# A change to a kernel

A Trainium2 kernel in raw Bass. Each change is traced through the code before it is run; then its result is given, and at the end why.

## The inputs

From the reference program:

~~~python
kernel_name = 'mk_xattn_ffn_d2_seqx_r4_2d2a1c'
~~~

The reference program's inputs, by name, type and shape:

~~~text
x: float32 [8, 256, 256]
ctx_1024: float32 [8, 256, 256]
L0_xattn_igate_w: float32 [8, 768]
L0_xattn_igate_b: float32 [8]
L0_xattn_fgate_w: float32 [8, 768]
L0_xattn_fgate_b: float32 [8]
L0_xattn_norm_w: float32 [256]
L0_ffn_Wg: float32 [256, 32]
L0_ffn_W1: float32 [32, 256, 128]
L0_ffn_W2: float32 [32, 128, 256]
L0_ffn_W3: float32 [32, 256, 128]
L0_ffn_Ws1: float32 [256, 256]
L0_ffn_Ws2: float32 [256, 256]
L0_ffn_Ws3: float32 [256, 256]
L1_xattn_pe: float32 [512, 64]
L1_xattn_W_in: float32 [256, 256]
L1_xattn_b_in: float32 [256]
L1_xattn_g_ln: float32 [256]
L1_xattn_beta_ln: float32 [256]
L1_xattn_Wp1: float32 [64, 320]
L1_xattn_bp1: float32 [320]
L1_xattn_Wp2: float32 [320, 256]
L1_xattn_bp2: float32 [256]
L1_xattn_a: float32 [1]
L1_xattn_g1: float32 [256]
L1_xattn_be1: float32 [256]
L1_xattn_W1a: float32 [256, 512]
L1_xattn_b1a: float32 [512]
L1_xattn_W1b: float32 [512, 256]
L1_xattn_b1b: float32 [256]
L1_xattn_g2: float32 [256]
L1_xattn_be2: float32 [256]
L1_xattn_W2a: float32 [256, 512]
L1_xattn_b2a: float32 [512]
L1_xattn_W2b: float32 [512, 256]
L1_xattn_b2b: float32 [256]
L1_ffn_w_router: float32 [256, 8]
L1_ffn_w_gating: float32 [256, 8]
L1_ffn_w_gate: float32 [8, 256, 1024]
L1_ffn_w_up: float32 [8, 256, 1024]
L1_ffn_w_down: float32 [8, 1024, 256]
~~~

## The kernel

This version passes the check below. Parts that the changes do not touch are left out, as marked.

~~~python
import concourse.bass as bass
from concourse import mybir
from contextlib import ExitStack
F32 = mybir.dt.float32
F32R = mybir.dt.float32r
BF16 = mybir.dt.bfloat16
U32 = mybir.dt.uint32
I32 = mybir.dt.int32
ALU = mybir.AluOpType
ACT = mybir.ActivationFunctionType
AXX = mybir.AxisListType.X
P = 128
B, SEQ, D = 8, 256, 256
NT = B * SEQ // P
# ... lines 15 to 17 left out
E1 = 8
FT = 96
BLK = 512
# ... lines 21 to 23 left out
U_FA, U_FB, U_L1 = 1, 3, 5
N_L1 = 32
TILES = B * SEQ * TOPK // P + E0
PAIRS = TILES // 2
EW = 3 * D
# ... lines 29 to 32 left out
PLAIN = 32
M_FA = 4
M_L1 = M_FA + 8
FIRST = 8
BLOCKS = (("A", 0), ("A", 1), ("B", 0), ("A", 2), ("B", 1), ("A", 3), ("B", 2), ("B", 3))
TURNS = (("A", 0), ("A", 1), ("B", 0), ("A", 2), ("B", 1), ("A", 3), ("L", 0), ("B", 2), ("B", 3), ("L", 1), ("L", 2), ("L", 3))
YG = 6
def build(nc, dram, out_d):
    ctx = ExitStack()
    with ctx:
        base = (nc.sbuf_base + 63) // 64 * 64
        ctx.enter_context(nc.sbuf_tensor("arena", [P, ARENA], mybir.dt.uint8))
        top = [base]
        start, end = {}, {}
        def at(name, shape, dt=F32, off=None):
            n = 2 if dt == BF16 else 4
            for s in shape[1:]:
                n *= s
            n = (n + 63) // 64 * 64
            if off is None:
                off = top[0]
                top[0] += n
            start[name], end[name] = off, off + n
            return nc.alloc_sbuf_tensor_at(name, shape, dt, offset=off)
# ... lines 57 to 59 left out
        xn = at("xn", [P, NT, D])
        xTH = at("xTH", [P, 2, NT * P], F32R)
        xTL = at("xTL", [P, 2, NT * P], F32R)
# ... lines 63 to 70 left out
        ident = at("ident", [P, P])
        bcv = at("bcv", [P, 7, D])
        cols = at("cols", [P, 19])
        sc0 = at("sc0", [P, NT, E0])
        sc1 = at("sc1", [P, NT, E0])
        sc2 = at("sc2", [P, NT, E0])
        sc3 = at("sc3", [P, NT, E0])
        selm = at("selm", [P, NT, E0], BF16)
        cw2 = at("cw2", [P, NT, 16])
        st = at("st", [P, NT, 6])
        mv = at("mv", [P, NT, 2])
# ... lines 82 to 85 left out
        sm = at("sm", [P, NT, 2])
        sm2 = at("sm2", [P, NT])
# ... lines 88 to 100 left out
        words = at("words", [1, PAIRS + 4], I32)
        ptab = at("ptab", [1, E0], I32)
        zcol = at("zcol", [P, 1])
        tri = at("tri", [P, 2, P], BF16)
        wg0 = at("wg0", [P, 2, E0])
        wg0H = at("wg0H", [P, 2, E0], F32R)
        wg0L = at("wg0L", [P, 2, E0], F32R)
        wg1 = at("wg1", [P, 2, 16])
        wg1H = at("wg1H", [P, 2, 16], F32R)
        wg1L = at("wg1L", [P, 2, 16], F32R)
        vext = at("vext", [P, NT, NH, DH + 1])
        maskT = at("maskT", [P, 384], BF16)
        idb = at("idb", [P, P], BF16)
        gwt = at("gwt", [P, 6, 16])
        gbias = at("gbias", [P, 1])
# ... lines 116 to 125 left out
        eS = at("eS", [P, 3, EW])
# ... lines 127 to 150 left out
        fH = at("fH", [P, 2, 2, BLK], F32R, start["eS"])
        fL0 = at("fL0", [P, 2, BLK], F32R, end["xnL"])
        fL1 = at("fL1", [P, 2, BLK], F32R, start["sg"])
        bT = at("bT", [P, 2, D], F32R, start["bcv"])
        oT = at("oT", [P, P], F32R, start["tri"])
        bf = at("bf", [P, 2, D], F32R, start["sc1"])
        bh = at("bh", [P, 2, D], F32, start["sc3"])
        vA = at("vA", [P, 2, NT], F32, start["sc2"])
# ... lines 159 to 166 stand in the diff
        xl = at("xl", [P, 4, 2, D], F32, start["ya"])
        yo = at("yo", [P, 4, 2, D], F32, end["xl"])
# ... lines 169 to 171 left out
        rh = at("rh", [P, 2, 2, P], F32, end["rs_"])
        cmpt = at("cmpt", [1, TILES, E0], F32, start["dcw"])
# ... lines 174 to 179 stand in the diff
        zn = at("zn", [P, B, 2, D], F32, start["ya"])
        Zs = at("Zs", [P, 2, 4, 512], F32, start["wS"])
# ... lines 182 to 203 left out
        ps = ctx.enter_context(nc.psum_tensor("ps", [P, 8, 512], F32))
        def sem(name):
            return ctx.enter_context(nc.semaphore(name))
# ... lines 207 to 222 left out
        id2_done = sem("id2_done")
# ... lines 224 to 265 left out
        xT_copied = sem("xT_copied")
        xT_high = sem("xT_high")
        xT_low = sem("xT_low")
# ... lines 269 to 271 left out
        logits_done = sem("logits_done")
        shifted_done = sem("shifted_done")
        exp_done = sem("exp_done")
        chosen_done = sem("chosen_done")
        counts_done = sem("counts_done")
# ... lines 277 to 286 stand in the diff
        residual_added = sem("residual_added")
        xs_d = nc.dram_tensor("slots_in", (TILES * P, D), F32, kind="Internal").ap()
# ... lines 289 to 322 left out
        evac_done = sem("evac_done")
        block = ctx.enter_context(nc.Block())
# ... lines 325 to 334 left out
        def f32(ap):
            return ap.bitcast(F32)
# ... lines 337 to 343 left out
        def _(sp):
            xv = dram["x"].rearrange("b (h p) d -> p (b h) d", p=P)
            cv = dram["ctx"].rearrange("b (h p) d -> p (b h) d", p=P)
            sp.dma_start(ident[:, :], dram["ident"]).then_inc(const_loaded, 16)
            sp.dma_start(x[:, :, :], xv).then_inc(x_loaded, 16)
            sp.dma_start(cx[:, :, :], cv).then_inc(ctx_loaded, 16)
            for t, n in ((gwt, "gw"), (gbias, "gbias"), (maskT, "maskT"), (bcv, "bcv"), (cols, "cols"), (iot, "iot"), (tilen, "tilen"),
                         (tri, "tri"), (wg0, "wg0"), (wg1, "wg1"), (alog, "alog"), (nl, "nl")):
                sp.dma_start(t[tuple(slice(None) for _ in t.shape)], dram[n]).then_inc(const_loaded, 16)
# ... lines 353 to 388 left out
        def _(dve):
            steps = [0]
            def link(ins):
                steps[0] += 1
                ins.then_inc(dve_step, 1)
                dve.wait_ge(dve_step, steps[0])
# ... lines 395 to 564 left out
            def bc(ap, k):
                return ap.unsqueeze(2).to_broadcast([P, NT, k])
# ... lines 567 to 674 left out
            dve.wait_ge(evac_done, 4 * M_FA)
            def tile_low(q, b):
                dve.wait_ge(tT_high, q + 1)
                wait(dve, tU_done, q - 1)
                dve.tensor_tensor(hL[:, b, :], ps[:, b, :], f32(hH[:, b, :]), ALU.subtract).then_inc(tT_low, 1)
# ... lines 680 to 684 left out
            def hidden_low(q, b):
                dve.wait_ge(tH_high, q + 1)
                wait(dve, tile_done, pairs_done(q - 1))
                dve.tensor_tensor(rhL[:, b, :, :], ps[:, 4 + b, 0:D].rearrange("p (t c) -> p t c", t=2), f32(rhH[:, b, :, :]),
                                  ALU.subtract).then_inc(tH_low, 1)
# ... lines 690 to 715 left out
            def turn(kind, g):
                return TURNS.index((kind, g))
            def combine(n):
                dve.wait_ge(gathered[n % YG], 64 * (n // YG + 1))
                for k in range(TOPK):
                    last = dve.scalar_tensor_tensor(x[:, n, :], slot_rows(n)[:, k, :], wk[:, n, k:k + 1], x[:, n, :], ALU.mult, ALU.add)
# ... lines 722 to 728 stand in the diff
                statistics(ya if kind == "B" else x, g)
                for n in range(4 * g, 4 * g + 4):
# ... lines 731 to 754 stand in the diff
                dve.wait_ge(silu_done, n + 1)
                dve.tensor_tensor(hL[:, n % 2, :], hF[:, n % 2, :], f32(hH[:, n % 2, :]), ALU.subtract).then_inc(h_low, 1)
            def block_out(kind, g):
                pos = BLOCKS.index((kind, g))
# ... lines 759 to 761 left out
                for t in range(4):
                    n = 4 * g + t
                    acc = ps[:, 4 + 2 * (pos % 2) + t // 2, (t % 2) * D:(t % 2 + 1) * D]
                    if kind == "A":
                        dve.scalar_tensor_tensor(ya[:, n, :], x[:, n, :], scl[:, 0, n:n + 1], acc, ALU.mult, ALU.add).then_inc(evac_done, 1)
                    else:
                        dve.tensor_tensor(x[:, n, :], acc, x[:, n, :], ALU.add).then_inc(evac_done, 1)
                dve.wait_ge(evac_done, 4 * (M_FA + pos + 1))
            def gated(g):
                for n in range(4 * g, 4 * g + 4):
                    dve.scalar_tensor_tensor(ya[:, n, :], ya[:, n, :], ofs[:, 0, n:n + 1], dcw[:, n, :], ALU.add, ALU.mult).then_inc(block_added, 1)
                dve.wait_ge(block_added, 4 * g + 4)
            def weight_low(kind, i):
                raw, high, low, gain = {"A": (rawA[:, i, :, :], blocks(wH, 1 - i, True), blocks(wL, 1 - i, True), 0),
                                        "B": (blocks(wS, 1 - i, True), fH[:, i, :, :], (fL0, fL1)[i], 4)}[kind]
                dve.wait_ge(w_high, 1 + 2 * "AB".index(kind) + i + 1)
# ... lines 778 to 780 left out
                dve.tensor_tensor(low[:, 1, :], raw[:, 1, :], f32(high[:, 1, :]), ALU.subtract).then_inc(w_low, 1)
# ... lines 782 to 785 left out
            dve.tensor_tensor(oT[:, :], ident[:, 0:1].to_broadcast([P, P]), ident[:, 1:2].to_broadcast([P, P]), ALU.add).then_inc(bias_ready, 1)
# ... lines 787 to 793 left out
            dve.wait_ge(bias_moved, 1)
# ... lines 795 to 801 stand in the diff
            combine(5)
            ffn_low("A", 0, 0)
            combine(6)
# ... lines 805 to 817 stand in the diff
            combine(8)
            ffn_low("A", 1, 2)
            ffn_low("A", 1, 3)
            turned_low("B", 0)
            combine(9)
            block_out("A", 1)
            ffn_low("B", 0, 0)
# ... lines 825 to 838 stand in the diff
            combine(13)
            block_out("B", 0)
            ffn_low("A", 2, 2)
            ffn_low("A", 2, 3)
            turned_low("B", 1)
            combine(14)
# ... lines 845 to 911 stand in the diff
                dve.wait_ge(silu_done, n + 1)
                dve.tensor_tensor(hF[:, b, :], sg[:, b, :], ps[:, 2 + b, :], ALU.mult).then_inc(mul_done, 1)
                dve.wait_ge(mul_done, n + 1 - PLAIN)
                wait(dve, down_done, n - 1)
                dve.tensor_copy(hH[:, b, :], hF[:, b, :]).then_inc(h_high, 1)
            def expert_low(it, local):
                n, b = it * 16 + (8 * U_L1 + local), local % 2
                dve.wait_ge(h_high, n + 1 - PLAIN)
                dve.tensor_tensor(hL[:, b, :], hF[:, b, :], f32(hH[:, b, :]), ALU.subtract).then_inc(h_low, 1)
            def mixed(it, pair, half):
                m = it * 8 + (M_L1 + pair)
                dve.wait_ge(down_done, it * 16 + (8 * U_L1 + 2 * pair + 2))
                wait(dve, evac_done, m * 4 - 12)
                for t in (2 * half, 2 * half + 1):
                    tile = pair % 4 * 4 + t
                    acc = ps[:, 4 + 2 * (pair % 2) + t // 2, (t % 2) * D:(t % 2) * D + D]
                    dve.scalar_tensor_tensor(x[:, tile, :], acc, cw2[:, tile, bass.ds(it, 1)], x[:, tile, :],
                                             ALU.mult, ALU.add).then_inc(evac_done, 1)
            def body(it, first=False):
                for local in range(16):
                    expert_step(it, local)
                    if local >= 3:
                        mixed(it, (local - 3) // 2, (local - 3) % 2)
# ... lines 935 to 940 stand in the diff
            for part in range(13, 16):
                mixed(N_L1 // 2 - 1, part // 2, part % 2)
        @block.scalar
        def _(act):
# ... lines 945 to 953 left out
            def mix_copy(j, dst):
                act.wait_ge(mixT_done, j + 1)
                act.activation(dst, ps[:, j % 4, :], ACT.Identity).then_inc(mixT_copied, 1)
# ... lines 957 to 963 left out
            act.activation(rg[:, :], ps[:, 4, 0:256], ACT.Identity, bias=gbias[:, :]).then_inc(gates_copied, 1)
            act.wait_ge(negabs_done, 1)
            act.activation(r2[64:, :], r1[64:, :], ACT.Exp).then_inc(softplus_done, 1)
# ... lines 967 to 973 left out
            act.activation(eE[:, :, :], rT[:, :, 64:128], ACT.Exp).then_inc(rowsT_copied, 1)
# ... lines 975 to 979 left out
            for i in range(B * NH):
# ... lines 981 to 983 left out
                act.activation(Dm[:, i % 2, 256:384], ps[:, 2 + i % 2, 256:384], ACT.Exp, bias=aT[:, 1, i:i + 1]).then_inc(decay_done, 1)
# ... lines 985 to 990 left out
            act.activation(rstd[:, :, :, :], rstd[:, :, :, :], ACT.Exp, scale=-0.5).then_inc(head_rstd, 1)
            act.activation(ea[:, :], alog[:, :], ACT.Exp).then_inc(window_done, 1)
            act.wait_ge(window_done, 1)
            act.activation(wnd[:, :], nl[:, :], ACT.Exp, scale=ea[:, :]).then_inc(window_done, 1)
# ... lines 995 to 1018 left out
            def copy_logits(q, width):
                for g in range(4):
                    act.wait_ge(logitsT_done, 4 * q + g + 1)
                    act.activation(lgT[0:width, g * 512:(g + 1) * 512], ps[0:width, 4 + g, :], ACT.Copy).then_inc(logitsT_copied, 1)
            def split_high(u, slot, loaded, plain=False):
                act.wait_ge(stage_loaded[slot], loaded)
                wait(act, down_done, (u - 1) * 8)
                act.activation(blocks(wH, slot, plain), blocks(wS, slot, plain), ACT.Copy).then_inc(w_high, 1)
            def silu(n, b, muls):
                wait(act, mul_done, n - 1 - muls)
                act.wait_ge(up_done, n + 1)
                act.activation(sg[:, b, :], ps[:, b, :], ACT.Silu).then_inc(silu_done, 1)
# ... lines 1031 to 1084 left out
            act.wait_ge(evac_done, 4 * M_FA)
# ... lines 1086 to 1110 left out
            def normalise(kind, g):
                src, dst = {"A": (x, xnA), "B": (ya, xnB), "L": (x, xnL)}[kind]
                j = 1 + "ABL".index(kind)
                act.wait_ge(scaled[kind], g + 1)
                if g:
                    act.wait_ge(xT_done, 8 + 2 * TURNS.index((kind, g - 1)) + 2)
                for t in range(4):
# ... lines 1118 to 1128 stand in the diff
                act.wait_ge(up_done, n + 1)
                wait_low(act, n - 1)
                act.activation(hF[:, n % 2, :], ps[:, n % 2, :], ACT.Silu, bias=cb[:, col:col + 1])
                act.wait_ge(down_done, n - 1)
                act.activation(hH[:, n % 2, :], ps[:, n % 2, :], ACT.Silu, bias=cb[:, col:col + 1]).then_inc(silu_done, 1)
            def weight_high(kind, i):
                raw, high, gain = {"A": (rawA[:, i, :, :], blocks(wH, 1 - i, True), 0),
                                   "B": (blocks(wS, 1 - i, True), fH[:, i, :, :], 4)}[kind]
# ... lines 1137 to 1185 left out
            turned("B", 2)
            ffn_silu("B", 2, 0)
            ffn_silu("B", 2, 1)
            normalise("B", 3)
# ... lines 1190 to 1220 stand in the diff
            def link(ins):
                steps[0] += 1
                ins.then_inc(pool_step, 1)
                pool.wait_ge(pool_step, steps[0])
# ... lines 1225 to 1234 left out
            pool.tensor_tensor(id2[:, :], ident[:, 0:64], ident[:, 64:128], ALU.add).then_inc(id2_done, 1)
            pool.wait_ge(id2_done, 1)
# ... lines 1237 to 1249 left out
            for b in range(B):
# ... lines 1251 to 1253 left out
                pool.tensor_tensor(hc, hN[:, b % 2, :].rearrange("p (g d) -> p g d", d=DH), rows_of(mean[:, b % 2, :, :]),
                                   ALU.subtract).then_inc(head_centred, 1)
# ... lines 1256 to 1263 left out
            def low_parts(r, groups=range(4)):
                for j in range(2 * groups[0], 2 * groups[-1] + 2):
                    g, c = j // 2, j % 2
                    pool.wait_ge(xT_high, 8 * r + j + 1)
                    pool.tensor_tensor(xTL[:, c, g * 512:(g + 1) * 512], tF[:, j % 2, :],
                                       f32(xTH[:, c, g * 512:(g + 1) * 512]), ALU.subtract).then_inc(xT_low, 1)
            def add_bias(r, which, g):
                pool.wait_ge(norm_done, NT * (r + 1) + 4 * g + 4)
                t = ya[:, 4 * g:4 * g + 4, :]
                pool.tensor_tensor(t, t, bcv[:, which:which + 1, :].to_broadcast([P, 4, D]), ALU.add).then_inc(bias_added, 1)
            def split_low(u, slot, plain=False):
                pool.wait_ge(w_high, u + 1)
                pool.tensor_tensor(blocks(wL, slot, plain), blocks(wS, slot, plain), f32(blocks(wH, slot, plain)),
                                   ALU.subtract).then_inc(w_low, 1)
            def low(n, b):
                pool.wait_ge(h_high, n + 1)
                pool.tensor_tensor(hL[:, b, :], hF[:, b, :], f32(hH[:, b, :]), ALU.subtract).then_inc(h_low, 1)
            def split_expert(e):
# ... lines 1282 to 1285 left out
                pool.tensor_tensor(high, eS[:, e % 3, :], zcol[:, :].to_broadcast([P, EW]), ALU.add).then_inc(ew_high, 1)
                pool.wait_ge(ew_high, e + 1)
                pool.tensor_tensor(low_, eS[:, e % 3, :], f32(high), ALU.subtract).then_inc(ew_ready, 1)
            low_parts(0)
            pool.wait_ge(w_high, 1)
            pool.tensor_tensor(sL[:, :], sS[:, :], f32(sH[:, :]), ALU.subtract).then_inc(w_low, 1)
# ... lines 1292 to 1303 left out
            pool.wait_ge(evac_done, 4 * M_FA)
# ... lines 1305 to 1312 left out
            def gather(n):
                wait(pool, combined, n - YG + 1)
                for k in range(TOPK):
# ... lines 1316 to 1359 stand in the diff
                if not last:
                    split_low(it * 2 + (U_L1 + 2), 1)
            with pool.Fori(0, N_L1 // 2 - 1) as it:
                experts(it, False)
# ... lines 1364 to 1369 stand in the diff
                src, g, c = (cx, xn)[j // 8], j % 8 // 2, j % 2
                wait(pe, mixT_copied, j - 3)
                if src is xn:
                    pe.wait_ge(norm_done, 4 * g + 4)
                for t in range(4):
                    last = pe.transpose(ps[:, j % 4, t * P:(t + 1) * P], src[:, 4 * g + t, c * P:(c + 1) * P], ident[:, :])
# ... lines 1376 to 1378 left out
            for b in range(B):
                for k in range(4):
# ... lines 1381 to 1390 stand in the diff
            def scores(i):
# ... lines 1392 to 1402 left out
                pe.matmul(ps[:, 2 + i % 2, 256:384], sel[:, i, :], MHL[:, P:SEQ], start=False, stop=True,
                          skip_group_check=True).then_inc(arg_done, 1)
# ... lines 1405 to 1422 left out
            for k in range(3):
# ... lines 1424 to 1429 stand in the diff
                first = 256 * (lt % 2) + lt // 2
                for k in range(3):
                    rows = P if k < 2 else 64
# ... lines 1433 to 1438 stand in the diff
                    for k in range(2):
# ... lines 1440 to 1445 stand in the diff
                    for k in range(2):
                        last = pe.matmul(ps[:, b, r * D:(r + 1) * D], kT[:, k, b * SEQ + r:(b + 1) * SEQ:2], Win[:, k, :],
# ... lines 1448 to 1453 stand in the diff
                    if j >= 4:
                        pe.wait_ge(xT_copied, 8 * r + j - 3)
                    pe.wait_ge(norm_done, NT * (r + 1) + 4 * g + 4)
                    for t in range(4):
                        last = pe.transpose(ps[:, j % 4, t * P:(t + 1) * P], xn[:, 4 * g + t, c * P:(c + 1) * P], ident[:, :])
                    last.then_inc(xT_done, 1)
            def logits(r, q, gH, gL, width):
                pe.wait_ge(gate_split, 1)
                for g in range(4):
                    pe.wait_ge(xT_low, 8 * r + 2 * g + 2)
                    i = 0
                    for k in range(2):
                        for a, w in ((xTH, gH), (xTL, gH), (xTH, gL)):
                            last = pe.matmul(ps[0:width, 4 + g, :], w[:, k, :], a[:, k, g * 512:(g + 1) * 512],
                                             start=i == 0, stop=i == 5)
                            i += 1
                    last.then_inc(logitsT_done, 1)
                pe.wait_ge(logitsT_copied, 4 * (q + 1))
                for n in range(NT):
                    last = pe.transpose(ps[:, 4, n * width:(n + 1) * width], lgT[0:width, n * P:(n + 1) * P],
                                        ident[0:width, 0:width])
                last.then_inc(logits_done, 1)
# ... lines 1476 to 1493 left out
            def down(n, local, m, slot, pair, opens, closes):
                c, b = local % 2, local % 2
                wait_low(pe, n + 1)
                if opens:
                    wait(pe, evac_done, (m - 1) * 4)
                for t in range(4):
                    o = ps[:, 4 + 2 * pair + t // 2, (t % 2) * D:(t % 2 + 1) * D]
                    col = 2 * BLK + c * D
                    for q, (h, w, s) in enumerate(((hH, wH, sH), (hL, wH, sH), (hH, wL, sL))):
                        last = pe.matmul(o, h[:, b, t * P:(t + 1) * P], piece(w, s, slot, col, D),
                                         start=(opens and t % 2 == 0 and q == 0), stop=(closes and q == 2), skip_group_check=True)
                last.then_inc(down_done, 1)
            transposes(0)
            logits(0, 0, wg0H, wg0L, E0)
            pe.wait_ge(chosen_done, 1)
# ... lines 1509 to 1514 stand in the diff
                    up(i, i, 0, None, 0)
# ... lines 1516 to 1543 left out
            pe.wait_ge(evac_done, 4 * M_FA)
# ... lines 1545 to 1600 left out
            for it in range(PAIRS // 4):
                v = ahead
                for j in range(4):
# ... lines 1604 to 1610 left out
                    hidden_transpose(q, j % 2)
# ... lines 1612 to 1625 stand in the diff
                if c == 0:
                    pe.wait_ge(xT_low, 8 + 2 * TURNS.index((kind, g)) + 2)
# ... lines 1628 to 1640 left out
            def ffn_down(kind, g, c):
# ... lines 1642 to 1644 left out
                if c == 0:
                    pe.wait_ge(evac_done, 4 * (M_FA + pos - 1))
# ... lines 1647 to 1652 left out
                for t in range(4):
# ... lines 1654 to 1656 left out
                    for q, (h, w) in enumerate(((hH, high), (hL, high), (hH, low))):
                        last = pe.matmul(o, h[:, n % 2, t * P:(t + 1) * P], w, start=False, stop=(c == 3 and q == 2),
                                         skip_group_check=True)
# ... lines 1660 to 1670 left out
            def block(kind, g, following, between=None):
                ffn_up(kind, g, 0)
                ffn_up(kind, g, 1)
                if between:
                    turn(*between)
                ffn_up(kind, g, 2)
                ffn_down(kind, g, 0)
                ffn_up(kind, g, 3)
                ffn_down(kind, g, 1)
                if following:
                    turn(*following)
                ffn_down(kind, g, 2)
                ffn_down(kind, g, 3)
            pe.wait_ge(first_loaded, 32)
            column_bias("A", [rawA[:, 0, :, :], rawA[:, 1, :, :]], 2)
# ... lines 1686 to 1707 stand in the diff
                down(it * 16 + (8 * U_L1 + local), local, it * 8 + (M_L1 + local // 2), 1 - local // 8, local // 2 % 2,
                     local % 2 == 0, local % 2 == 1)
            def experts(it, last):
                for local in range(16):
                    if local < 14:
                        expert_up(it, local + 2)
                    elif not last:
                        expert_up(it + 1, local - 14)
# ... lines 1716 to 1723 stand in the diff
    n = 4 * FT
# ... lines 1725 to 1739 left out
    tri = np.stack([(t < s) * 1.0, np.ones((P, P))], 1)
    nl = -np.stack([2 * p, 2 * (p + P), 2 * p + 1, 2 * (p + P) + 1], 1)
    f = np.float32
    return {"ident": np.eye(P).astype(f), "fz": forward(p).astype(f), "fw": fw.astype(f), "gi": gfull.astype(f),
            "maskT": mask, "tri": tri, "nl": nl.astype(f), "iot": np.tile(np.arange(E0), (P, 1)).astype(f),
# ... lines 1745 to 1756 left out
    A = constants(np)
# ... lines 1758 to 1789 left out
    A = {k: np.ascontiguousarray(v) for k, v in A.items()}
# ... lines 1791 to 1795 left out
~~~

## The check

Each version is built for the chip and then run in the instruction-level simulator with its race detector on. The run must end, and the outputs must be finite and agree with the reference within bounds. A version can fail by a data race, a semaphore race, a deadlock, NaN or inf, wrong values, a read of memory that it has not written, or a refusal by the build. The simulator fills memory that was never written with NaN and refuses most reads of bytes that still belong to an earlier tile. The race detector takes semaphore waits and drains, with what follows from them, as order. Queue order serves between TensorE's matmuls and transposes, except in the row-tile case below; on another engine it does not order a compute instruction's write after an earlier compute instruction's read, whatever the distance. It also counts as data races, when nothing orders them, two engines on one PSUM bank and 32-partition quadrant, reads included; two matmuls from different row tiles of one tiling mode into one bank and quadrant; and two Pool instructions in which different Q7 cores both read or both write the same 16 partitions, the cores being counted from each operand's start partition. A wait on an engine's compute instruction covers its earlier compute instructions. Most reads of SBUF or PSUM bytes last written under another tensor's name are refused, padding included.

## Change 1, to the kernel above

~~~diff
--- before.py
+++ after.py
@@ -159,8 +159,8 @@
         scl = at("scl", [P, 4, NT], F32, end["vA"])
         ofs = at("ofs", [P, 4, NT], F32, end["scl"])
         cb = at("cb", [P, 8], F32, end["ofs"])
-        half = at("half", [P, 2, 4], F32, end["cb"])
-        assert end["fH"] <= end["eS"] and end["fL0"] <= end["xn"] and end["half"] <= end["sc2"] and end["oT"] <= end["tri"]
+        u8 = at("u8", [P, 2, 4], F32, end["cb"])
+        assert end["fH"] <= end["eS"] and end["fL0"] <= end["xn"] and end["u8"] <= end["sc2"] and end["oT"] <= end["tri"]
         eHL = at("eHL", [P, RING, 2, EW], F32R, start["wS"])
         assert end["eHL"] <= end["wL"]
         eFlat = eHL[:, :, :, :].rearrange("p r a c -> p (r a c)")
@@ -174,6 +174,8 @@
         upf = at("upf", [1, PAIRS + 4], F32, end["cmpt"])
         downf = at("downf", [1, PAIRS + 4], F32, end["upf"])
         downw = at("downw", [1, PAIRS + 4], I32, end["downf"])
+        wg1HL = at("wg1HL", [P, 2, 2, 16], F32R, start["wg1H"])
+        assert start["wg1L"] == end["wg1H"] and end["wg1HL"] == end["wg1L"]
         lgT = at("lgT", [E0, NT * P], F32, start["vext"])
         yg = at("yg", [P, 4, TOPK, D], F32, start["vext"])
         assert end["yg"] <= end["vext"]
@@ -277,10 +279,8 @@
         cw_done = sem("cw_done")
         bias_ready = sem("bias_ready")
         bias_moved = sem("bias_moved")
-        half_set = sem("half_set")
         columns_ready = sem("columns_ready")
-        spread = {k: sem("spread" + k) for k in "ABL"}
-        rooted = {k: sem("rooted" + k) for k in "ABL"}
+        logits_read = sem("logits_read")
         scaled = {k: sem("scaled" + k) for k in "ABL"}
         normed = {k: sem("normed" + k) for k in "ABL"}
         block_added = sem("block_added")
@@ -722,7 +722,7 @@
                     if k < TOPK - 1:
                         link(last)
                 last.then_inc(combined, 1)
-            def spreads(kind, g):
+            def scales(kind, g):
                 r = slice(4 * g, 4 * g + 4)
                 if kind == "A":
                     dve.wait_ge(combined, 4 * g + 4)
@@ -731,24 +731,25 @@
                     last = dve.bn_aggr(mv[:, n, :], st[:, n, :])
                 link(last)
                 last = dve.tensor_scalar(vA[:, 0, r], mv[:, r, 1], EPS, None, ALU.add)
+                j = 1 + "ABL".index(kind)
+                v, y, u, o = vA[:, 0, r], scl[:, j, r], u8[:, 0, :], ofs[:, j, r]
+                m = mv[:, r, 0]
                 if kind == "A":
                     last = dve.tensor_scalar(vA[:, 1, r], mv[:, r, 1], 1.0 + EPS, EPS * EPS, ALU.mult, ALU.add)
-                last.then_inc(spread[kind], 1)
-                dve.wait_ge(spread[kind], g + 1)
-            def scales(kind, g):
-                r = slice(4 * g, 4 * g + 4)
-                dve.wait_ge(rooted[kind], g + 1)
-                if kind == "A":
-                    dve.scalar_tensor_tensor(ofs[:, 0:2, r], mv[:, r, 0].unsqueeze(1).to_broadcast([P, 2, 4]), -1.0, scl[:, 0:2, r],
-                                             ALU.mult, ALU.mult).then_inc(scaled[kind], 1)
-                else:
-                    j = 1 + "ABL".index(kind)
-                    dve.scalar_tensor_tensor(ofs[:, j, r], mv[:, r, 0], -1.0, scl[:, j, r], ALU.mult, ALU.mult).then_inc(scaled[kind], 1)
+                    v, y, u, o = vA[:, 0:2, r], scl[:, 0:2, r], u8[:, :, :], ofs[:, 0:2, r]
+                    m = m.unsqueeze(1).to_broadcast([P, 2, 4])
+                link(last)
+                link(dve.tensor_scalar(y.bitcast(I32), v.bitcast(I32), -0.5, 1597463007.0, ALU.mult, ALU.add))
+                for _ in range(3):
+                    link(dve.tensor_tensor(u, y, y, ALU.mult))
+                    link(dve.scalar_tensor_tensor(u, u, -0.5, v, ALU.mult, ALU.mult))
+                    link(dve.scalar_tensor_tensor(y, u, 1.5, y, ALU.add, ALU.mult))
+                dve.scalar_tensor_tensor(o, m, -1.0, y, ALU.mult, ALU.mult).then_inc(scaled[kind], 1)
                 dve.wait_ge(scaled[kind], g + 1)
-            def turned_low(kind, g):
+            def turned_low(kind, g, bank=2):
                 for c in range(2):
                     dve.wait_ge(xT_copied, 8 + 2 * turn(kind, g) + c + 1)
-                    dve.tensor_tensor(xTL[:, c, g * 512:(g + 1) * 512], ps[:, 2 + c, :], f32(xTH[:, c, g * 512:(g + 1) * 512]),
+                    dve.tensor_tensor(xTL[:, c, g * 512:(g + 1) * 512], ps[:, bank + c, :], f32(xTH[:, c, g * 512:(g + 1) * 512]),
                                       ALU.subtract).then_inc(xT_low, 1)
             def ffn_low(kind, g, c):
                 n = FIRST + 4 * BLOCKS.index((kind, g)) + c
@@ -795,7 +796,6 @@
             dve.tensor_tensor(cb[:, :], ps[:, 1, 0:8], cols[:, 8:16], ALU.add).then_inc(columns_ready, 1)
             combine(2)
             combine(3)
-            spreads("A", 0)
             scales("A", 0)
             combine(4)
             turned_low("A", 0)
@@ -805,13 +805,11 @@
             ffn_low("A", 0, 1)
             combine(7)
             ffn_low("A", 0, 2)
-            spreads("A", 1)
+            scales("A", 1)
             ffn_low("A", 0, 3)
-            scales("A", 1)
             block_out("A", 0)
             turned_low("A", 1)
             gated(0)
-            spreads("B", 0)
             ffn_low("A", 1, 0)
             scales("B", 0)
             ffn_low("A", 1, 1)
@@ -825,14 +823,12 @@
             combine(10)
             ffn_low("B", 0, 1)
             combine(11)
-            spreads("A", 2)
             ffn_low("B", 0, 2)
             scales("A", 2)
             ffn_low("B", 0, 3)
             gated(1)
-            spreads("B", 1)
+            scales("B", 1)
             turned_low("A", 2)
-            scales("B", 1)
             ffn_low("A", 2, 0)
             combine(12)
             ffn_low("A", 2, 1)
@@ -845,67 +841,70 @@
             block_out("A", 2)
             ffn_low("B", 1, 0)
             combine(15)
-            spreads("A", 3)
             ffn_low("B", 1, 1)
             scales("A", 3)
+            ffn_low("B", 1, 2)
             gated(2)
-            ffn_low("B", 1, 2)
-            spreads("B", 2)
             ffn_low("B", 1, 3)
             scales("B", 2)
             turned_low("A", 3)
-            spreads("L", 0)
+            scales("L", 0)
             block_out("B", 1)
             ffn_low("A", 3, 0)
-            scales("L", 0)
             ffn_low("A", 3, 1)
-            spreads("L", 1)
             turned_low("L", 0)
             ffn_low("A", 3, 2)
             ffn_low("A", 3, 3)
             turned_low("B", 2)
+            scales("L", 1)
             block_out("A", 3)
             ffn_low("B", 2, 0)
             gated(3)
-            spreads("B", 3)
             ffn_low("B", 2, 1)
             scales("B", 3)
             ffn_low("B", 2, 2)
-            scales("L", 1)
             ffn_low("B", 2, 3)
             turned_low("B", 3)
             block_out("B", 2)
             ffn_low("B", 3, 0)
-            spreads("L", 2)
+            scales("L", 2)
             ffn_low("B", 3, 1)
             turned_low("L", 1)
-            scales("L", 2)
             ffn_low("B", 3, 2)
             ffn_low("B", 3, 3)
             turned_low("L", 2)
             block_out("B", 3)
-            spreads("L", 3)
             scales("L", 3)
-            turned_low("L", 3)
-            l1 = ps[:, 4, 0:NT * 16].rearrange("p (n a e) -> p n a e", n=NT, a=2)
-            s1 = sc0[:, :, 0:16].rearrange("p n (a e) -> p n a e", a=2)
-            smb = sm[:, :, :].unsqueeze(3).to_broadcast([P, NT, 2, E1])
-            dve.wait_ge(logits_done, 2)
-            link(dve.tensor_reduce(sm[:, :, :], l1, AXX, ALU.max))
-            link(dve.tensor_tensor(s1, l1, smb, ALU.subtract))
-            dve.tensor_scalar(s1[:, :, 1, :], s1[:, :, 1, :], 10.0, None, ALU.mult).then_inc(shifted_done, 1)
-            dve.wait_ge(exp_done, 2)
-            link(dve.tensor_reduce(sm[:, :, :], s1, AXX, ALU.add))
-            link(dve.reciprocal(sm[:, :, :], sm[:, :, :]))
-            link(dve.tensor_tensor(s1, s1, smb, ALU.mult))
-            link(dve.tensor_tensor(sc1[:, :, 0:8], s1[:, :, 0, :], s1[:, :, 1, :], ALU.mult))
-            link(dve.tensor_reduce(sm2[:, :], sc1[:, :, 0:8], AXX, ALU.add))
-            link(dve.tensor_scalar(sm2[:, :], sm2[:, :], 1e-9, None, ALU.add))
-            link(dve.reciprocal(sm2[:, :], sm2[:, :]))
-            for a in range(2):
-                last = dve.tensor_tensor(cw2[:, :, a:16:2], sc1[:, :, 0:8], bc(sm2[:, :], E1), ALU.mult)
-            last.then_inc(cw_done, 1)
-            dve.wait_ge(cw_done, 1)
+            def router_shift(bank, first, count, order):
+                r = slice(first, first + count)
+                both = ps[:, bank, 0:count * 32].rearrange("p (n h f) -> p n h f", n=count, h=2)
+                s1 = sc0[:, r, 0:16]
+                s1v = s1.rearrange("p n (a e) -> p n a e", a=2)
+                dve.wait_ge(logits_done, 1 + order)
+                link(dve.tensor_copy(s1, both[:, :, 0, :]))
+                dve.tensor_tensor(s1, s1, both[:, :, 1, :], ALU.add).then_inc(logits_read, 1)
+                dve.wait_ge(logits_read, order)
+                link(dve.tensor_reduce(sm[:, r, :], s1v, AXX, ALU.max))
+                link(dve.tensor_tensor(s1v, s1v, sm[:, r, :].unsqueeze(3).to_broadcast([P, count, 2, E1]), ALU.subtract))
+                dve.tensor_scalar(s1v[:, :, 1, :], s1v[:, :, 1, :], 10.0, None, ALU.mult).then_inc(shifted_done, 1)
+            def router_weights(first, count, order):
+                r = slice(first, first + count)
+                s1v = sc0[:, r, 0:16].rearrange("p n (a e) -> p n a e", a=2)
+                s2 = sc1[:, r, 0:8]
+                dve.wait_ge(exp_done, 1 + order)
+                link(dve.tensor_reduce(sm[:, r, :], s1v, AXX, ALU.add))
+                link(dve.reciprocal(sm[:, r, :], sm[:, r, :]))
+                link(dve.tensor_tensor(s1v, s1v, sm[:, r, :].unsqueeze(3).to_broadcast([P, count, 2, E1]), ALU.mult))
+                link(dve.tensor_tensor(s2, s1v[:, :, 0, :], s1v[:, :, 1, :], ALU.mult))
+                link(dve.tensor_reduce(sm2[:, r], s2, AXX, ALU.add))
+                link(dve.tensor_scalar(sm2[:, r], sm2[:, r], 1e-9, None, ALU.add))
+                link(dve.reciprocal(sm2[:, r], sm2[:, r]))
+                for a in range(2):
+                    last = dve.tensor_tensor(cw2[:, r, a:16:2], s2, sm2[:, r].unsqueeze(2).to_broadcast([P, count, E1]), ALU.mult)
+                last.then_inc(cw_done, 1)
+                dve.wait_ge(cw_done, order)
+            router_shift(5, 0, 12, 1)
+            router_weights(0, 12, 1)
             def expert_step(it, local):
                 n, b = it * 16 + (8 * U_L1 + local), local % 2
                 wait_low(dve, n - 1)
@@ -935,6 +934,12 @@
                     elif not first:
                         mixed(it - 1, (local + 13) // 2, (local + 13) % 2)
                     expert_low(it, local)
+                    if first and local == 0:
+                        turned_low("L", 3, bank=6)
+                    if first and local == 1:
+                        router_shift(6, 12, 4, 2)
+                    if first and local == 2:
+                        router_weights(12, 4, 2)
             body(0, first=True)
             with dve.Fori(1, N_L1 // 2) as it:
                 body(it)
@@ -1118,11 +1123,11 @@
                     n = 4 * g + t
                     act.activation(dst[:, t, :], src[:, n, :], ACT.Identity, scale=scl[:, j, n:n + 1],
                                    bias=ofs[:, j, n:n + 1]).then_inc(normed[kind], 1)
-            def turned(kind, g):
+            def turned(kind, g, bank=2):
                 i = TURNS.index((kind, g))
                 for c in range(2):
                     act.wait_ge(xT_done, 8 + 2 * i + c + 1)
-                    act.activation(xTH[:, c, g * 512:(g + 1) * 512], ps[:, 2 + c, :], ACT.Identity).then_inc(xT_copied, 1)
+                    act.activation(xTH[:, c, g * 512:(g + 1) * 512], ps[:, bank + c, :], ACT.Identity).then_inc(xT_copied, 1)
             def ffn_silu(kind, g, c):
                 n = FIRST + 4 * BLOCKS.index((kind, g)) + c
                 col = (0 if kind == "A" else 4) + c
@@ -1190,31 +1195,38 @@
             ffn_silu("B", 2, 2)
             ffn_silu("B", 2, 3)
             turned("B", 3)
+            split_high(U_L1, 1, 16 * (U_L1 // 2))
             normalise("L", 1)
             ffn_silu("B", 3, 0)
             ffn_silu("B", 3, 1)
             turned("L", 1)
             normalise("L", 2)
-            split_high(U_L1, 1, 16 * (U_L1 // 2))
             ffn_silu("B", 3, 2)
             ffn_silu("B", 3, 3)
             turned("L", 2)
             normalise("L", 3)
-            turned("L", 3)
-            copy_logits(1, 16)
-            act.wait_ge(shifted_done, 2)
-            s1 = sc0[:, :, 0:16]
-            act.activation(s1, s1, ACT.Exp).then_inc(exp_done, 1)
-            def experts(it, last):
+            def exponentials(first, count, order):
+                s1 = sc0[:, first:first + count, 0:16]
+                act.wait_ge(shifted_done, 1 + order)
+                act.activation(s1, s1, ACT.Exp).then_inc(exp_done, 1)
+            def expert_silu(it, local, last):
+                silu(it * 16 + (8 * U_L1 + local), local % 2, PLAIN)
+                if local == 2:
+                    split_high(it * 2 + (U_L1 + 1), 0, it * 16 + 16 * (U_L1 // 2 + 1))
+                if local == 10 and not last:
+                    split_high(it * 2 + (U_L1 + 2), 1, it * 16 + 16 * (U_L1 // 2 + 1))
+            exponentials(0, 12, 1)
+            for local in range(16):
+                expert_silu(0, local, False)
+                if local == 1:
+                    turned("L", 3, bank=6)
+                if local == 3:
+                    exponentials(12, 4, 2)
+            with act.Fori(1, N_L1 // 2 - 1) as it:
                 for local in range(16):
-                    silu(it * 16 + (8 * U_L1 + local), local % 2, PLAIN)
-                    if local == 2:
-                        split_high(it * 2 + (U_L1 + 1), 0, it * 16 + 16 * (U_L1 // 2 + 1))
-                    if local == 10 and not last:
-                        split_high(it * 2 + (U_L1 + 2), 1, it * 16 + 16 * (U_L1 // 2 + 1))
-            with act.Fori(0, N_L1 // 2 - 1) as it:
-                experts(it, False)
-            experts(N_L1 // 2 - 1, True)
+                    expert_silu(it, local, False)
+            for local in range(16):
+                expert_silu(N_L1 // 2 - 1, local, True)
         @block.gpsimd
         def _(pool):
             steps = [0]
@@ -1316,44 +1328,16 @@
                     pool.indirect_dma_start(slot_rows(n)[:, k, :], None, ys_d, bass.IndirectOffsetOnAxis(ap=idG[:, n, k:k + 1], axis=0),
                                             bounds_check=TILES * P - 1, oob_is_err=False).then_inc(gathered[n % YG], 16)
             def add_residual(g):
-                pool.wait_ge(block_added, 4 * g + 4)
+                pool.wait_ge(scaled["B"], g + 1)
                 t = x[:, 4 * g:4 * g + 4, :]
                 pool.tensor_tensor(t, t, ya[:, 4 * g:4 * g + 4, :], ALU.add).then_inc(residual_added, 1)
-            def root(kind, g):
-                r = slice(4 * g, 4 * g + 4)
-                pool.wait_ge(spread[kind], g + 1)
-                if kind == "A":
-                    pool.tensor_tensor(scl[:, 0:2, r], vA[:, 0:2, r], half[:, :, :], ALU.pow).then_inc(rooted[kind], 1)
-                else:
-                    pool.tensor_tensor(scl[:, 1 + "ABL".index(kind), r], vA[:, 0, r], half[:, 0, :], ALU.pow).then_inc(rooted[kind], 1)
-            pool.memset(half[:, :, :], -0.5).then_inc(half_set, 1)
-            for n in range(6):
+            for n in range(12):
                 gather(n)
-            pool.wait_ge(half_set, 1)
-            root("A", 0)
-            for n in range(6, 10):
+            add_residual(0)
+            for n in range(12, 16):
                 gather(n)
-            root("A", 1)
-            gather(10)
-            gather(11)
-            root("B", 0)
-            add_residual(0)
-            gather(12)
-            gather(13)
-            root("A", 2)
-            gather(14)
-            gather(15)
-            root("B", 1)
-            add_residual(1)
-            root("A", 3)
-            root("B", 2)
-            add_residual(2)
-            root("L", 0)
-            root("L", 1)
-            root("B", 3)
-            add_residual(3)
-            root("L", 2)
-            root("L", 3)
+            for g in range(1, 4):
+                add_residual(g)
             split_low(U_L1, 1)
             def experts(it, last):
                 split_low(it * 2 + (U_L1 + 1), 0)
@@ -1364,6 +1348,9 @@
             experts(N_L1 // 2 - 1, True)
         @block.tensor
         def _(pe):
+            def spare(bank, count):
+                for _ in range(count):
+                    pe.matmul(ps[:, bank, 0:384], idb[:, :], maskT[:, :], start=True, stop=True)
             pe.wait_ge(const_loaded, 13 * 16)
             pe.wait_ge(ctx_loaded, 16)
             for j in range(16):
@@ -1381,10 +1368,13 @@
                     rhs = (qT, kT)[k // 2][:, k % 2, b * SEQ:(b + 1) * SEQ]
                     last = pe.matmul(ps[:, 4, 0:SEQ], gateW[:, k, b, :], rhs, start=(b == 0 and k == 0), stop=(b == B - 1 and k == 3))
             last.then_inc(gates_done, 1)
+            pe.wait_ge(id2_done, 1)
+            spare(6, 42)
             pe.wait_ge(rows_done, 1)
             for h in range(2):
                 last = pe.transpose(ps[:, 5, h * P:(h + 1) * P], AE[:, h * P:(h + 1) * P], ident[:, :])
             last.then_inc(rowsT_done, 1)
+            spare(6, 10)
             pe.wait_ge(sel_done, 1)
             pe.wait_ge(vext_done, 1)
             pe.wait_ge(rowsT_copied, 1)
@@ -1424,6 +1414,7 @@
                 rows = P if k < 2 else 64
                 last = pe.matmul(ps[0:rows, k, :], Wp1[:, k * P:k * P + rows], peT[:, :], start=True, stop=True)
             last.then_inc(pos1_done, 1)
+            spare(3, 36)
             pe.wait_ge(pos1_silu, 1)
             pe.wait_ge(head_read, B)
             for lt in range(4):
@@ -1433,6 +1424,7 @@
                     last = pe.matmul(ps[:, 4 + lt // 2, (lt % 2) * D:(lt % 2 + 1) * D], h1T[0:rows, k, first:first + 255:2],
                                      Wp2[0:rows, k, :], start=k == 0, stop=k == 2)
             last.then_inc(pos2_done, 1)
+            spare(3, 30)
             pe.wait_ge(filt_done, 1)
             for e in range(2):
                 for f in range(4):
@@ -1440,6 +1432,7 @@
                         last = pe.matmul(ps[0:FT, 2 * e + f // 2, (f % 2) * D:(f % 2 + 1) * D], FW[:, 2 * e + k, f, :],
                                          wf[:, 2 * e + k, :], start=k == 0, stop=k == 1)
             last.then_inc(filtF_done, 1)
+            spare(4, 8)
             pe.wait_ge(filtF_copied, 1)
             for b in range(B):
                 for r in range(2):
@@ -1448,6 +1441,7 @@
                                          start=k == 0, stop=k == 1)
                 last.then_inc(zlin_done, 1)
             pe.wait_ge(zlin_copied, B)
+            spare(5, 220)
             def transposes(r):
                 for j in range(8):
                     g, c = j // 2, j % 2
@@ -1509,6 +1503,7 @@
             rhs = selm[:, :, :].rearrange("p n e -> p (n e)")
             pe.matmul(ps[:, 6, :], tri[:, 0, :], rhs, start=True, stop=True)
             pe.matmul(ps[:, 5, :], tri[:, 1, :], rhs, start=True, stop=True).then_inc(counts_done, 1)
+            spare(7, 80)
             pe.wait_ge(xT_copied, 8)
             for i in range(9):
                 if i < 8:
@@ -1612,14 +1607,15 @@
                     if q:
                         tile_down(q - 1, (j + 1) % 2, v[j])
             tile_down(PAIRS - 1, 1, wrap)
-            def turn(kind, g):
+            def turn(kind, g, idle=0, bank=2):
                 i = TURNS.index((kind, g))
                 src = {"A": xnA, "B": xnB, "L": xnL}[kind]
+                pe.wait_ge(xT_low, 8 + 2 * i)
+                spare(bank, idle)
                 pe.wait_ge(normed[kind], 4 * g + 4)
                 for c in range(2):
-                    pe.wait_ge(xT_low, 8 + 2 * (i - 1) + c + 1 if i else 8)
                     for t in range(4):
-                        last = pe.transpose(ps[:, 2 + c, t * P:(t + 1) * P], src[:, t, c * P:(c + 1) * P], ident[:, :])
+                        last = pe.transpose(ps[:, bank + c, t * P:(t + 1) * P], src[:, t, c * P:(c + 1) * P], ident[:, :])
                     last.then_inc(xT_done, 1)
             def ffn_up(kind, g, c):
                 n = FIRST + 4 * BLOCKS.index((kind, g)) + c
@@ -1686,22 +1682,28 @@
             for i in range(2):
                 pe.wait_ge(stage_loaded[1 - i], 16 + 16 * i)
             column_bias("B", [blocks(wS, 1, True), blocks(wS, 0, True)], 6).then_inc(bias_moved, 1)
-            turn("A", 0)
+            turn("A", 0, 130)
             pe.wait_ge(columns_ready, 1)
             block("A", 0, None)
-            turn("A", 1)
+            turn("A", 1, 16)
             block("A", 1, ("B", 0))
-            block("B", 0, ("A", 2))
+            block("B", 0, ("A", 2, 16))
             block("A", 2, ("B", 1))
             block("B", 1, ("A", 3))
             block("A", 3, ("B", 2), ("L", 0))
             block("B", 2, ("B", 3))
-            block("B", 3, None, ("L", 1))
-            turn("L", 2)
-            turn("L", 3)
-            pe.wait_ge(evac_done, 4 * M_L1)
-            pe.wait_ge(xT_low, 32)
-            logits(3, 1, wg1H, wg1L, 16)
+            block("B", 3, ("L", 2), ("L", 1))
+            def router_logits(bank, first, count):
+                for n in range(first, first + count):
+                    o = ps[:, bank, (n - first) * 32:(n - first) * 32 + 32]
+                    for k in range(2):
+                        pe.matmul(o, xTH[:, k, n * P:(n + 1) * P], wg1HL[:, :, k, :], start=k == 0, stop=False, skip_group_check=True)
+                        last = pe.matmul(o[:, 0:16], xTL[:, k, n * P:(n + 1) * P], wg1H[:, k, :], start=False, stop=k == 1,
+                                         skip_group_check=True)
+                last.then_inc(logits_done, 1)
+            pe.wait_ge(evac_done, 4 * (M_L1 - 1))
+            pe.wait_ge(xT_low, 8 + 2 * len(TURNS) - 2)
+            router_logits(5, 0, 12)
             def expert_up(it, local):
                 up(it * 16 + (8 * U_L1 + local), local, it * 2 + (U_L1 + local // 8), 1 - local // 8, PLAIN)
             def expert_down(it, local):
@@ -1716,8 +1718,25 @@
                     expert_down(it, local)
             expert_up(0, 0)
             expert_up(0, 1)
-            pe.wait_ge(cw_done, 1)
-            with pe.Fori(0, N_L1 // 2 - 1) as it:
+            pe.wait_ge(evac_done, 4 * M_L1)
+            turn("L", 3, bank=6)
+            expert_up(0, 2)
+            pe.wait_ge(logits_read, 1)
+            expert_down(0, 0)
+            expert_up(0, 3)
+            pe.wait_ge(xT_low, 8 + 2 * len(TURNS))
+            router_logits(6, 12, 4)
+            expert_down(0, 1)
+            expert_up(0, 4)
+            pe.wait_ge(logits_read, 2)
+            expert_down(0, 2)
+            for local in range(3, 16):
+                if local < 14:
+                    expert_up(0, local + 2)
+                else:
+                    expert_up(1, local - 14)
+                expert_down(0, local)
+            with pe.Fori(1, N_L1 // 2 - 1) as it:
                 experts(it, False)
             experts(N_L1 // 2 - 1, True)
 def constants(np):
~~~

### Trace

1. Hunks in order.
- `half` is renamed `u8` in the same bytes.
- `wg1HL` [P,2,2,16] F32R is placed at `start["wg1H"]`, with an assert on its span.
- Semaphores `half_set`, `spread*` and `rooted*` go; `logits_read` comes.
- `spreads` and `scales` merge into one DVE routine with an integer-seeded inverse root on `vA`, `scl`, `u8`, `ofs`.
- `turned_low`, `turned` and `turn` gain `bank`.
- The DVE schedule is reordered. The router splits into `router_shift` and `router_weights`, for 12 tiles and then 4, on `sc0`, `sc1`, `sm`, `sm2`, `cw2`.
- `body` gets first-trip extras.
- ACT moves `split_high`, drops `copy_logits(1, 16)`, adds `exponentials`, and peels trip 0.
- Pool drops `root` and waits on `scaled["B"]`.
- PE gains `spare` matmuls on banks 2 to 7, `idle` in `turn`, `router_logits` in banks 5 and 6, and a peeled trip 0.

2. `scales`: is the seed legal and accurate? `link(dve.tensor_scalar(y.bitcast(I32), v.bitcast(I32), -0.5, 1597463007.0, ALU.mult, ALU.add))` converts integers to fp32. The Trainium skill (VectorE) says such integers are exact only below 2^24, so a seed near 1.6e9 minus half the bits is off by tens to hundreds of units in about 8 million per binade. That is relative 1e-5, against the trick's own 3 percent. Three Newton passes, u = y*y, u = -0.5*u*v, y = (u+1.5)*y, take 3e-2 to fp32 rounding. Every step has `link`, so reads see completed writes. For A, `v`, `y`, `u`, `o` are all [P,2,4] and `m` is broadcast to [P,2,4]. The shapes agree.

3. `u8` is first written by `link(dve.tensor_tensor(u, y, y, ALU.mult))` before it is read. No reader of `half` remains in the printed code after `root` goes.

4. Pool: can gathers and residuals block each other? `gather(11)` needs combined 6. `add_residual(0)` needs scaled["B"] 1, which DVE gives after `combine(7)`; `combine(8)` to `combine(11)` use gathers already issued. `gather(12)` to `gather(15)` follow, needed from `combine(12)` on. Then g = 1..3 wait for scaled["B"] 2, 3, 4, in the order DVE produces them. No cycle. The stronger wait also puts the `ya` statistics before the add.

5. Early `split_high(U_L1, 1, ...)`: does it overwrite A weights in `wH`? Its wait is down_done 4*8 = 32. FFN blocks start at 8, and ("A",3) is position 5, ending at 8+24 = 32. The wait covers the last A down. The B high weights are in `fH`, not `wH`.

6. Block ("B",3) with two turns. PE runs up0, up1, turn L1, up2, down0, up3, down1, turn L2, down2, down3. ACT runs normalise L1, silu 0, 1, turned L1, normalise L2, silu 2, 3, turned L2. normalise L2 waits for xT_done 8+18+2 = 28, met by turn L1, and for scaled["L"] 3, which DVE gives after `ffn_low("B", 3, 0)`. turn L2 waits for xT_low 8+20 = 28, met by `turned_low("L", 1)`. No cycle.

7. Banks around the router. B2 accumulates in banks 4, 5 and B3 in 6, 7. `pe.wait_ge(evac_done, 4 * (M_L1 - 1))` is 44, the end of B2, so bank 5 is free. xT_low 8+24-2 = 30 means L2 is complete. Before the first expert down opens banks 4 and 5, `pe.wait_ge(logits_read, 1)` closes DVE's read of bank 5. L3 transposes into banks 6, 7 after evac_done 48. `router_logits(6, 12, 4)` waits for xT_low 32, which follows the ACT and DVE reads of both banks. `pe.wait_ge(logits_read, 2)` precedes `expert_down(0, 2)`, which opens banks 6, 7.

8. First expert trip as a possible deadlock. PE up0, up1, turn L3; ACT silu 0, 1, turned L3; DVE step 0, low 0, turned_low L3. PE up2, down0, up3 need DVE step 1 at the latest, which follows turned_low L3. Then router_logits gives logits_done 3 for `router_shift(6, 12, 4, 2)` at local 1. At local 2, `router_weights` needs exp_done 3, given after silu 3, whose up3 has been issued. Mixing starts at local 3, after cw2 is written. The middle and last trips keep the old order with `it` from 1 to 14 and then 15.

9. Router PSUM groups. Each tile's 32 columns start with start=True at k=0, then the xTL product adds to columns 0..15. The Trainium skill (PSUM) says a starting matmul clears the bank's bits, not its data. The groups are sequential, so an earlier group is complete when the next start clears its bits. 12*32 = 384 columns fit. DVE copies one half, then adds the other, with one PSUM input per instruction.

10. `spare` matmuls: `pe.matmul(ps[:, bank, 0:384], idb[:, :], maskT[:, :], start=True, stop=True)` has matching bf16 operands and 384 columns in one bank. Bank 7 after the first logits is safe, because `pe.wait_ge(logitsT_copied, 4 * (q + 1))` ordered the ACT reads. In `turn`, the bank is reused after xT_low 8+2*i. For i = 0 that is only 8, and earlier readers of bank 2 in the pair loop are in left-out lines. The writer of `idb` and the readers of banks 3, 4, 5 and 6 in the early phases are also left out, so those remain open and no fault is shown there.

11. `wg1HL`: geometry first. `wg1H` is 2*16*4 = 128 bytes, already a multiple of 64, and `wg1L` follows directly. `wg1HL` is 256 bytes over both, and its second axis selects H or L. The asserts hold, and `wg1HL[:, :, k, :]` gives 32 columns in H, L order. The numbers would be right.

12. Who writes these bytes under the name `wg1HL`? The name comes from a new `at(...)` call, which makes a separate tensor through `alloc_sbuf_tensor_at(name, ...)`. The diff has no write to it, only the read `wg1HL[:, :, k, :]`. The lines that fill the high and low parts are left out but unchanged, and the passing version had no such tensor, so they cannot write through it. That version read `wg1H` and `wg1L` in `logits(3, 1, wg1H, wg1L, 16)`, so the bytes were last written under those names. The check refuses most reads of bytes last written under another tensor's name. This differs from `eFlat`, which is a rearranged view of the same tensor. The sibling read `wg1H[:, k, :]` uses its own name and is unaffected.

13. Weighing. Semaphore counts, bank ownership, the inverse root and the peeled trip close. The unseen bank readers behind `spare` could give an earlier race, but nothing printed shows one. The read of `wg1HL` in the first matmul of `router_logits(5, 0, 12)` happens on every schedule and has no writer under that name. The forecast is a refused read of bytes belonging to `wg1H` and `wg1L`.

Verdict before the run: it reads memory that it has not written, or goes out of bounds (chance of passing: 10 in 100).

### Result

The version read memory that it had not written, or went out of bounds.

~~~text
RuntimeError: Attempt to read data for sbuf tensor wg1HL_165 (id: 123) accessed memory that's potentially conflicting with
  - wg1H_101 (line 56, 
~~~

## Trying a fix

Step 12 found this fault. The refused read is of `wg1HL_165` (id 123); the bytes still belong to `wg1H_101`. Line 56 stands in the part about `wg1H`, where the text is cut, so a likely `wg1L` entry is not visible.

~~~diff
--- before.py
+++ after.py
@@ -175,6 +175,4 @@
         downf = at("downf", [1, PAIRS + 4], F32, end["upf"])
         downw = at("downw", [1, PAIRS + 4], I32, end["downf"])
-        wg1HL = at("wg1HL", [P, 2, 2, 16], F32R, start["wg1H"])
-        assert start["wg1L"] == end["wg1H"] and end["wg1HL"] == end["wg1L"]
         lgT = at("lgT", [E0, NT * P], F32, start["vext"])
         yg = at("yg", [P, 4, TOPK, D], F32, start["vext"])
@@ -1698,5 +1696,8 @@
                     o = ps[:, bank, (n - first) * 32:(n - first) * 32 + 32]
                     for k in range(2):
-                        pe.matmul(o, xTH[:, k, n * P:(n + 1) * P], wg1HL[:, :, k, :], start=k == 0, stop=False, skip_group_check=True)
+                        pe.matmul(o[:, 0:16], xTH[:, k, n * P:(n + 1) * P], wg1H[:, k, :], start=k == 0, stop=False,
+                                  skip_group_check=True)
+                        pe.matmul(o[:, 16:32], xTH[:, k, n * P:(n + 1) * P], wg1L[:, k, :], start=False, stop=k == 1,
+                                  skip_group_check=True)
                         last = pe.matmul(o[:, 0:16], xTL[:, k, n * P:(n + 1) * P], wg1H[:, k, :], start=False, stop=k == 1,
                                          skip_group_check=True)
~~~

Both halves are now read under the names that wrote them. At k=0 the starting matmul clears the bank's written-bits, so the `wg1L` product overwrites columns 16 to 31 without its own start, and k=1 adds. Column layout, 384-column total and semaphore counts stay. `down` already uses such a shared start. The remaining risk is a second fault that the refusal hid, such as a bank reader or operand overlay behind `spare` in left-out lines. Chance of passing: 77 in 100.

The patched version passed the check.

The run confirms that reading `wg1H` and `wg1L` apart passes; the patched version was not run on a chip. By the code's arithmetic the patch only quiets the check, for the same bytes give the same products. It gives up the joined 32-column read: six matmuls a tile instead of four. The lines that write the halves are left out; that the check accepts the reads under `wg1H` and `wg1L` shows, by its own rule, that the halves were written under these names. Another place is the allocation, with both halves as views of one tensor.

## Why change 1 failed

The rule is the check's own: "Most reads of SBUF or PSUM bytes last written under another tensor's name are refused". Before the change `logits(3, 1, wg1H, wg1L, 16)` read each half under its own name.

By the code's arithmetic only the checker objects. The bytes are the intended values, as the patched version reads the same bytes and passes, and the TensorE queue had already passed `pe.wait_ge(gate_split, 1)` in `logits(0, 0, ...)`. That this wait covers the writers of both halves rests on left-out lines; the patch adds no wait, and the race detector accepts its reads. This was not run on a chip.

The trace in hindsight. The forecast was right, and by the real cause: step 12 decided it, asking who writes the bytes under the new name after step 11 had found the geometry sound.

Step 8 is inexact where it says "PE up2, down0, up3 need DVE step 1". `expert_up(0, 2)` needs the multiply of step 0, and for `expert_down(0, 0)` the low part is n = 40, given by `expert_low(it, local)` at local 0, before `turned_low("L", 3, bank=6)` and before step 1. The absence of a cycle stands.

Steps 4, 8 and 10 lean on left-out lines: the `wait` helper, `up`, the `idb` writer and earlier bank readers. Not all early readers that step 10 calls left out are so: the printed `rg` line reads bank 4, and the printed `Dm` line reads banks 2 and 3. The patched version keeps the `spare` matmuls and passes, so step 10's doubt about a race is settled for the checker.

To carry over. When a change lays a new tensor name over existing buffers and reads through it, check that the last writes of those bytes use that name; matching offsets and asserts do not satisfy a checker that tracks bytes by tensor, whereas reads under the writers' names, or views of one allocation, do.
